# A change to a kernel

A Trainium2 kernel in Tile for eight cores. Each change is traced through the code before it is run; then its result is given, and at the end why.

## The inputs

From the reference program:

~~~python
kernel_name = 'mk_flamingo_gated_d1_seqx_r4_a84ed0'
~~~

The reference program's inputs, by name, type and shape, before any split over the cores:

~~~text
x: bfloat16 [1, 2048, 256]
ctx_768: bfloat16 [1, 1601, 192]
g_xattn: bfloat16 [1]
g_ffn: bfloat16 [1]
L0_xattn_Wq: bfloat16 [256, 256]
L0_xattn_bq: bfloat16 [256]
L0_xattn_Wk: bfloat16 [192, 256]
L0_xattn_bk: bfloat16 [256]
L0_xattn_Wv: bfloat16 [192, 256]
L0_xattn_bv: bfloat16 [256]
L0_xattn_W1: bfloat16 [256, 512]
L0_xattn_b1: bfloat16 [512]
L0_xattn_W2: bfloat16 [512, 256]
L0_xattn_b2: bfloat16 [256]
L0_ffn_Wg: bfloat16 [256, 16]
L0_ffn_bg: bfloat16 [16]
L0_ffn_w1: bfloat16 [16, 256, 256]
L0_ffn_b1: bfloat16 [16, 1]
L0_ffn_w2: bfloat16 [16, 256, 256]
L0_ffn_b2: bfloat16 [16, 1]
L0_ffn_w3: bfloat16 [16, 256, 256]
L0_ffn_b3: bfloat16 [16, 1]
~~~

## The kernel

This version passes the check below. Parts that the changes do not touch are left out, as marked.

~~~python
import concourse.tile as tile
from concourse import bass
from concourse import mybir
from concourse.kernels.custom_comms.mesh import tile_mesh_allgather_device
F32 = mybir.dt.float32
BF16 = mybir.dt.bfloat16
I32 = mybir.dt.int32
ALU = mybir.AluOpType
ACT = mybir.ActivationFunctionType
AX = mybir.AxisListType
GROUPS = [list(range(8))]
NTOK = 256
# ... lines 13 to 22 left out
class CountingPE:
    def __init__(self, pe):
        self.pe, self.cols = pe, 0.0
    def matmul(self, out, lhsT, rhs, **kw):
# ... lines 27 to 29 left out
        self.cols += n * lhsT.shape[0] / 128
        return self.pe.matmul(out, lhsT=lhsT, rhs=rhs, **kw)
    def transpose(self, out, in_, ident):
        self.cols += in_.shape[0] * in_.shape[0] / 128
# ... lines 34 to 36 left out
def robust(tc, nc, ins, out, P, Q):
    V, S, G, T = nc.vector, nc.scalar, nc.gpsimd, nc.tensor
    C = 64
    with (
        tc.sbuf_pool(name="r_const", bufs=1) as cp,
        tc.sbuf_pool(name="r_work", bufs=1) as wp,
        tc.sbuf_pool(name="r_rot", bufs=3) as rp,
        tc.psum_pool(name="r_ps", bufs=2) as pp,
    ):
# ... lines 46 to 48 left out
        ctx = ins["ctx_768"][0]
        nc.scalar.dma_start(out=ctx_sb[:, 0:4, :], in_=ctx[0:512].rearrange("(k p) d -> p k d", p=128))
# ... lines 51 to 58 left out
        nc.sync.dma_start(out=ctx_sb[:, 4:12, :], in_=ctx[512:1536].rearrange("(k p) d -> p k d", p=128))
        nc.sync.dma_start(out=ctx_sb[0:65, 12, :], in_=ctx[1536:1601])
# ... lines 61 to 103 left out
        G.affine_select(out=idf[:], in_=idf[:], compare_op=ALU.not_equal, fill=1.0, base=0,
# ... lines 105 to 121 left out
        G.affine_select(out=smask[:], in_=smask[:], compare_op=ALU.is_ge, fill=0.0, base=0,
                        pattern=[[-16, 8], [0, 8]], channel_multiplier=1)
        G.affine_select(out=smask[:], in_=smask[:], compare_op=ALU.is_ge, fill=0.0, base=15,
# ... lines 125 to 167 left out
        tp = pp.tile([128, 2, 256], BF16, tag="r_sm", name="r_tpq")
# ... lines 169 to 173 left out
        qp = pp.tile([128, 2, 256], F32, tag="r_sm", name="r_qp")
# ... lines 175 to 187 left out
        for c in range(4):
            k0, k1 = 4 * c, min(4 * c + 4, KT)
            n = min(NKEY, k1 * 128) - k0 * 128
            tA = pp.tile([128, 2, 512], BF16, tag="r_sm", name="r_tA")
# ... lines 192 to 198 left out
            for j in range(2):
                kp = pp.tile([128, 512], F32, tag="r_sm", name="r_kp")
# ... lines 201 to 205 left out
            for k in range(k0, k1):
                kn = min(128, NKEY - k * 128)
                vp = pp.tile([128, 256], F32, tag="r_sm", name="r_vp")
# ... lines 209 to 217 left out
        for t in range(2):
            for h in range(NH):
                j, a, b = h // 8, h % 8 // 2, h % 2
                for c in range(4):
                    n = min(512, NKEY - 512 * c)
                    mp = pp.tile([128, 512], F32, tag="r_sm", name="r_mp")
# ... lines 224 to 239 left out
        def scores(us):
            sc = pp.tile([128, 3, 512], F32, tag="r_big", name="r_sc")
# ... lines 242 to 253 left out
        def pv(us, pt):
            for i, (j, k, a) in enumerate(us):
                kn = min(128, NKEY - k * 128)
                if j not in accs:
                    accs[j] = pp.tile([128, 2, 256], F32, tag="r_sm", name="r_acc")
# ... lines 259 to 264 left out
        def normalize(j):
            sm = wp.tile([128, 2, 256], F32, name=f"sums{j}")
            V.stream_shuffle(out=sm[:], in_=accs[j][:], mask=shuf)
            V.reciprocal(sm[:], sm[:])
            V.tensor_tensor(out=aT[:, 2 * j : 2 * j + 2, :], in0=accs[j][:], in1=sm[:], op=ALU.mult)
# ... lines 270 to 280 left out
        hp = pp.tile([128, 4, 256], F32, tag="r_big", name="r_hp")
# ... lines 282 to 288 left out
        yp = pp.tile([128, 2, 256], F32, tag="r_sm", name="r_yp")
# ... lines 290 to 304 left out
        tpf = pp.tile([128, 2, 256], F32, tag="r_sm", name="r_tpf")
# ... lines 306 to 309 left out
        lp = pp.tile([128, 256], F32, tag="r_sm", name="r_lp")
# ... lines 311 to 359 left out
        np_ = pp.tile([128, 8], F32, tag="r_sm", name="r_np_")
# ... lines 361 to 374 left out
        slot = wp.tile([128, 256], F32, name="r_slot")
        V.tensor_tensor(out=slot[:], in0=cum[:], in1=msk[:], op=ALU.mult)
        tps = pp.tile([128, 2, 2, 16], F32, tag="r_sm", name="r_tps")
# ... lines 378 to 396 left out
        vps = pp.tile([128, 8, 2], F32, tag="r_sm", name="r_vps")
# ... lines 398 to 404 left out
        for c in range(2):
            cs = slice(512 * c, 512 * c + 512)
            gp = pp.tile([128, 2, 512], F32, tag="r_big", name="r_gp")
# ... lines 408 to 413 left out
            src = xs
            for l, dst in ((0, h1), (1, h2)):
                lp_ = pp.tile([128, 2, 512], F32, tag="r_big", name="r_lp_")
                for m in range(2):
                    T.matmul(lp_[:, m, :], lhsT=ones[:], rhs=ebr[:, l, 8 * c : 8 * c + 8, :].rearrange("p e s -> p (e s)"),
                             start=True, stop=False, skip_group_check=True)
                for e in range(8):
                    for m in range(2):
                        for k in range(2):
                            T.matmul(lp_[:, m, 64 * e : 64 * e + 64],
                                     lhsT=we[l][:, 8 * c + e, k, m * 128 : m * 128 + 128],
                                     rhs=src[:, k, 512 * c + 64 * e : 512 * c + 64 * e + 64],
                                     start=False, stop=(k == 1), skip_group_check=True)
                S.activation(dst[:, :, cs], lp_[:], ACT.Relu)
                src = dst
            y3 = pp.tile([128, 4, 256], F32, tag="r_big", name="r_y3")
            for e in range(8):
                for k in range(2):
                    T.matmul(y3[64 * (e % 2) : 64 * (e % 2) + 64, e // 2, :],
                             lhsT=h2[:, k, 512 * c + 64 * e : 512 * c + 64 * e + 64],
                             rhs=we[2][:, 8 * c + e, k, :], start=(k == 0), stop=(k == 1), skip_group_check=True)
            for i in range(4):
                I = 4 * c + i
                V.tensor_scalar(out=yS[:, I, :], in0=y3[:, i, :], scalar1=b3c[:, I : I + 1], scalar2=vs[:, I : I + 1],
                                op0=ALU.add, op1=ALU.mult)
            stp = pp.tile([128, 4, 256], BF16, tag="r_sm", name="r_stp")
            for i in range(4):
                for t in range(2):
                    T.transpose(stp[:, i, t * 128 : t * 128 + 128],
                                Sb[:, t, 8 * c + 2 * i : 8 * c + 2 * i + 2, :].rearrange("p e s -> p (e s)"), idb[:])
            S.copy(ST[:, 4 * c : 4 * c + 4, :], stp[:])
        op = pp.tile([128, 2, 256], F32, tag="r_sm", name="r_op")
        res = wp.tile([128, 2, 256], BF16, name="r_res")
        for t in range(2):
            for i in range(8):
                T.matmul(op[:, t, :], lhsT=ST[:, i, t * 128 : t * 128 + 128], rhs=yS[:, i, :],
                         start=(i == 0), stop=(i == 7), skip_group_check=True)
            V.scalar_tensor_tensor(out=res[:, t, :], in0=op[:, t, :], scalar=tg[:, 1:2], in1=x1[:, t, :],
                                   op0=ALU.mult, op1=ALU.add)
        every = wp.tile([128, 8, 512], BF16, name="r_every")
        tile_mesh_allgather_device(tc, every[:], res[:].rearrange("p t d -> p (t d)"), "R p f -> S p R f", replica_groups=GROUPS)
        nc.sync.dma_start(out=out[0].rearrange("(r t p) d -> p r t d", r=8, p=128),
                          in_=every[:].rearrange("p r (t d) -> p r t d", t=2))
def kernel(tc, ins, outs):
    nc = tc.nc
    out = outs[0]
    ins = {k: v[tuple(slice(None) for _ in v.shape)] for k, v in ins.items()}
    P = "L0_xattn_"
    Q = "L0_ffn_"
    with tc.sbuf_pool(name="flag", bufs=1) as fp:
        flag = fp.tile([1, 1], I32, name="flag")
        fast(tc, nc, ins, out, P, Q, flag)
        rv = nc.values_load(flag[0:1, 0:1], min_val=0, max_val=1)
        with tc.If(rv > 0):
            robust(tc, nc, ins, out, P, Q)
def fast(tc, nc, ins, out, P, Q, flag):
    V, S, G, T = nc.vector, nc.scalar, nc.gpsimd, CountingPE(nc.tensor)
    S.preload_act_table_set("natural_log_exp_and_others")
    KT, NKEY = 5, 4 * 128 + 65
    with (
        tc.sbuf_pool(name="const", bufs=1) as cp,
        tc.sbuf_pool(name="work", bufs=1) as wp,
        tc.sbuf_pool(name="rot", bufs=3) as rp,
        tc.manual_schedule(),
    ):
        x_sb = wp.tile([128, 2, 256], BF16, name="x_sb")
        ctx_sb = wp.tile([128, KT, 192], BF16, name="ctx_sb")
        ctx = ins["ctx_768"][0]
        wk = wp.tile([96, 2, 256], BF16, name="wk")
        wv = wp.tile([96, 2, 256], BF16, name="wv")
        wq = wp.tile([128, 2, 256], BF16, name="wq")
        bqr = wp.tile([128, 256], BF16, name="bqr")
        V.memset(bqr[:], 0.0)
        def load_ctx(eng, k0, k1):
            eng.dma_start(out=ctx_sb[:, k0:k1, :], in_=ctx[128 * k0 : 128 * k1].rearrange("(k p) d -> p k d", p=128))
        nc.sync.dma_start(out=x_sb[:], in_=ins["x"][0].rearrange("(t p) d -> p t d", p=128))
        load_ctx(S, 0, 2)
        nc.sync.dma_start(out=wk[:], in_=ins[P + "Wk"].rearrange("(k p) d -> p k d", p=96))
        S.dma_start(out=wq[:], in_=ins[P + "Wq"].rearrange("(k p) d -> p k d", p=128))
        nc.sync.dma_start(out=bqr[0:1], in_=ins[P + "bq"].unsqueeze(0))
# ... lines 494 to 506 stand in the diff
        V.memset(onb[:], 1.0)
        epsc = cp.tile([128, 1], F32, name="epsc")
        V.memset(epsc[:], EPS)
        ctT = wp.tile([96, 2, KT * 128], BF16, name="ctT")
        vA = wp.tile([128, KT, NH, 17], BF16, name="vA")
        G.memset(vA[:, :, :, 16:17], 1.0)
        kvs = wp.tile([128, 256 + 272], BF16, name="kvs")
        kvr = wp.tile([128, 8, 256 + 272], BF16, name="kvr")
        G.memset(kvs[:, 256:528].rearrange("p (h d) -> p h d", d=17)[:, :, 16:17], 1.0)
        par_i = cp.tile([128, 2], I32, name="par_i")
        par = cp.tile([128, 2], F32, name="par")
        gx_b = wp.tile([128, 2], BF16, name="gx_b")
        nc.sync.dma_start(out=gx_b[:, 0:1], in_=ins["g_xattn"].partition_broadcast(128))
        nc.sync.dma_start(out=gx_b[:, 1:2], in_=ins["g_ffn"].partition_broadcast(128))
        w1f = wp.tile([128, 2, 512], BF16, name="w1f")
        nc.sync.dma_start(out=w1f[:], in_=ins[P + "W1"].rearrange("(k p) d -> p k d", p=128))
        bvc = wp.tile([128, 2], BF16, name="bvc")
        nc.sync.dma_start(out=bvc[:], in_=ins[P + "bv"].rearrange("(k p) -> p k", p=128))
        b1r = wp.tile([1, 512], BF16, name="b1r")
        nc.sync.dma_start(out=b1r[:], in_=ins[P + "b1"].unsqueeze(0))
        w2f = wp.tile([128, 4, 256], BF16, name="w2f")
        nc.sync.dma_start(out=w2f[:], in_=ins[P + "W2"].rearrange("(k p) d -> p k d", p=128))
        b2r = wp.tile([1, 256], BF16, name="b2r")
        nc.sync.dma_start(out=b2r[:], in_=ins[P + "b2"].unsqueeze(0))
        wg_b = wp.tile([128, 2, 16], BF16, name="wg_b")
        nc.sync.dma_start(out=wg_b[:], in_=ins[Q + "Wg"].rearrange("(k p) e -> p k e", p=128))
        eb = wp.tile([1, 2, 16], BF16, name="eb")
        nc.sync.dma_start(out=eb[:, 0, :], in_=ins[Q + "b1"].rearrange("e o -> o e"))
        nc.sync.dma_start(out=eb[:, 1, :], in_=ins[Q + "b2"].rearrange("e o -> o e"))
        eb3 = wp.tile([128, 16], BF16, name="eb3")
        nc.sync.dma_start(out=eb3[:], in_=ins[Q + "b3"].rearrange("e o -> (e o)").partition_broadcast(128))
        we = [wp.tile([128, NE, 2, 256], BF16, name="e" + n) for n in ("w1", "w2", "w3")]
        idf = cp.tile([128, 128], F32, name="idf")
        G.tensor_copy(idf[:], idb[:])
        tri = cp.tile([128, 128], BF16, name="tri")
        G.affine_select(out=tri[:], in_=onb[:, 0:128], compare_op=ALU.is_ge, fill=0.0, base=0,
                        pattern=[[1, 128]], channel_multiplier=-1)
        def blockmask(name, n, w):
            t = cp.tile([128, n], F32, name=name)
            G.memset(t[:], 1.0)
            G.affine_select(out=t[:], in_=t[:], compare_op=ALU.is_ge, fill=0.0, base=0,
                            pattern=[[-w, n]], channel_multiplier=1)
            G.affine_select(out=t[:], in_=t[:], compare_op=ALU.is_ge, fill=0.0, base=w - 1,
                            pattern=[[w, n]], channel_multiplier=-1)
            return t
        smask = blockmask("smask", 8, 16)
        vm = blockmask("vm", 4, 32)
        blk = cp.tile([128, 2, 16], BF16, name="blk")
        G.memset(blk[:], 0.0)
        for j in range(2):
            G.tensor_copy(blk[:, j, 8 * j : 8 * j + 8], smask[:])
        iot = cp.tile([128, 25], F32, name="iot")
        G.iota(iot[:], pattern=[[1, 25]], base=0, channel_multiplier=0, allow_small_or_imprecise_dtypes=True)
        io1 = cp.tile([128, C], BF16, name="io1")
        G.iota(io1[:], pattern=[[1, C]], base=1, channel_multiplier=0, allow_small_or_imprecise_dtypes=True)
        send = wp.tile([128, 28], F32, name="send")
        G.memset(send[:], 0.0)
        G.memset(send[:, 0:1], 3.0e38)
        esum = cp.tile([128, 16], BF16, name="esum")
        tg = cp.tile([128, 2], F32, name="tg")
        ge = cp.tile([128, 2], F32, name="ge")
        b1g = cp.tile([128, 512], BF16, name="b1g")
        b2g = cp.tile([128, 256], BF16, name="b2g")
        G.memset(b1g[:], 0.0)
        G.memset(b2g[:], 0.0)
        w2g = cp.tile([128, 4, 256], BF16, name="w2g")
        b3c = cp.tile([128, 4], F32, name="b3c")
        b3t = cp.tile([128, 4, 4], F32, name="b3t")
        ebr = cp.tile([128, 2, 2, 8, C], BF16, name="ebr")
        G.memset(ebr[:], 0.0)
        wg = cp.tile([128, 2, 16], F32, name="wg")
        wgc = cp.tile([128, 2, 16], F32, name="wgc")
        xnT = wp.tile([128, 2, 2, 128], BF16, name="xnT")
        qbd = wp.tile([128, 2, 2, 2, 128], BF16, name="qbd")
        kT = wp.tile([128, 2, KT * 128], BF16, name="kT")
        x1 = wp.tile([128, 2, 256], F32, name="x1")
        xb = wp.tile([128, 2, 256], BF16, name="xb")
        lgr = wp.tile([128, 2, 8, 16], F32, name="lgr")
        lgt = lgr[:, :, 0, :]
        lg = wp.tile([128, 2, 24 + 128], F32, name="lg")
# ... lines 587 to 606 left out
        with tc.psum_pool(name="ps", bufs=2) as pp:
            def sm(shape, dt, name):
                return pp.tile(shape, dt, tag="sm", name=name, bufs=1)
            def big(shape, dt, name):
                return pp.tile(shape, dt, tag="sc", name=name, bufs=3)
            class QHalf:
# ... lines 613 to 620 left out
                def trans(self):
                    tp = sm([128, 2, 128], BF16, "tpq")
# ... lines 623 to 625 left out
                def proj(self, j):
                    t = self.t
                    js = slice(j * 128, j * 128 + 128)
                    qp = sm([128, 128], F32, "qp")
                    T.matmul(qp[:], lhsT=bqr[:, js], rhs=onb[:, 0:128], start=True, stop=False)
                    for d in range(2):
                        T.matmul(qp[:], lhsT=wq[:, d, js], rhs=xnT[:, d, t, :], start=False, stop=(d == 1))
                    V.tensor_tensor(out=qbd[:, t, j], in0=qp[:].unsqueeze(1).to_broadcast([128, 2, 128]),
                                    in1=par[:].unsqueeze(2).to_broadcast([128, 2, 128]), op=ALU.mult)
            def warm(dst, n, start=True):
                w = dst.shape[-1]
                while n >= 64:
                    c = int(min(w, n))
                    T.matmul(dst[:, 0:c], lhsT=onb[:, 0:128], rhs=onb[:, 0:c], start=start, stop=True,
                             skip_group_check=True)
                    n -= c
            class KV:
# ... lines 643 to 646 left out
                def trans(self, part=None, act=False):
# ... lines 648 to 650 left out
                    if part != 1:
                        if act:
                            self.tA = big([96, 2, 512], BF16, "tA0")
                        else:
                            self.tA = sm([96, 2, 512], BF16, "tA")
# ... lines 656 to 667 left out
                def key(self, j, act=False, kp=None):
                    kp = sm([128, 512], F32, "kp") if kp is None else kp
                    for d in range(2):
                        T.matmul(kp[:, 0 : self.n], lhsT=wk[:, d, j * 128 : j * 128 + 128], rhs=ctT[:, d, self.cs],
                                 start=(d == 0), stop=(d == 1))
                    if act:
                        S.copy(kT[:, j, self.cs], kp[:, 0 : self.n])
                    else:
                        V.tensor_copy(kT[:, j, self.cs], kp[:, 0 : self.n])
            def val(*ks):
                kn = min(128, NKEY - ks[-1] * 128)
                vp = sm([128, 2, 256], F32, "vp")
                for i, k in enumerate(ks):
                    for d in range(2):
                        T.matmul(vp[0:kn, i, :], lhsT=ctT[:, d, k * 128 : k * 128 + kn], rhs=wv[:, d, :],
                                 start=(d == 0), stop=(d == 1), skip_group_check=True)
                V.tensor_copy(vA[0:kn, ks[0] : ks[-1] + 1, :, 0:16],
                              vp[0:kn, 0 : len(ks)].rearrange("p i (h d) -> p i h d", d=16))
            ownT = wp.tile([96, 2, 128], BF16, name="ownT")
            def own_trans():
                tA = sm([96, 2, 128], BF16, "tAo")
                for d in range(2):
                    T.transpose(tA[:, d, :], ctx_own[:, 96 * d : 96 * d + 96], idb[:])
                V.tensor_copy(ownT[:], tA[:])
            def own_key():
                kp = sm([128, 2, 128], F32, "kpo")
# ... lines 694 to 698 left out
            def own_val():
                vp = sm([128, 256], F32, "vpo")
# ... lines 701 to 705 left out
            def own_send():
# ... lines 707 to 734 left out
            spare = {}
            avq = []
            def scores(n, hf, us):
                sc = big([128, 2, 4, 128], F32, "sc")
                kn = 65 if us[0][0] == 6 else 128
                for h in range(2):
                    for i, (kp, j, a) in enumerate(us):
                        k, jj = (2 * kp + h, j) if kp < 6 else (12, h)
                        T.matmul(sc[0:kn, i, 2 * h : 2 * h + 2, :],
                                 lhsT=key_of(k, jj, a),
                                 rhs=qbd[32 * a : 32 * a + 32, hf, jj], start=True, stop=True, skip_group_check=True)
                pt = rp.tile([128, 2, 4, 128], BF16, name="pt", bufs=8)
                S.activation(pt[0:kn, 0 : len(us)], sc[0:kn, 0 : len(us)], ACT.Exp, scale=0.25)
                avq.append((hf, us, pt, kn))
            def av():
                hf, us, pt, kn = avq.pop(0)
                first = False
                for i, (kp, j, a) in enumerate(us):
                    for h in range(2):
                        k, jj = (2 * kp + h, j) if kp < 6 else (12, h)
                        if hf not in accs:
                            full = pp.tile([128, 512], F32, tag="acc", name="acc", bufs=1)
                            accs[hf] = full[:, 0 : NH * 17].rearrange("p (h d) -> p h d", d=17)
                            spare[hf] = full[:, NH * 17 : 512]
                            first = True
                        for b in range(2):
                            hd = 8 * jj + 2 * a + b
                            T.matmul(accs[hf][:, hd, :], lhsT=pt[0:kn, i, 2 * h + b, :], rhs=val_of(k, kn, hd),
                                     start=first, stop=False, skip_group_check=True)
                            first = False
            class Tail:
# ... lines 766 to 769 left out
                    self.at = rp.tile([128, NH, 16], BF16, name="at")
# ... lines 771 to 773 left out
                def norm(self):
                    acc = accs[self.t]
                    V.reciprocal(self.rcp[:], acc[:, :, 16:17])
                    V.tensor_tensor(out=self.at[:], in0=acc[:, :, 0:16], in1=self.rcp[:].to_broadcast([128, NH, 16]),
                                    op=ALU.mult)
                def trans(self):
                    ap_ = sm([128, 2, 128], BF16, "ap_")
# ... lines 781 to 783 left out
                def hidden(self, h, act, hp=None):
                    hp = sm([128, 2, 128], F32, "hp") if hp is None else hp.rearrange("p (i k) -> p i k", i=2)
# ... lines 786 to 797 left out
                def out_tok(self, part):
                    t = self.t
                    if part == 0 and t == 0:
                        self.yp = sm([128, 256], F32, "yp")
# ... lines 802 to 811 left out
                def out_dim_x(self):
                    for d in range(2):
                        ds = slice(d * 128, d * 128 + 128)
                        T.matmul(self.yT[:, d, :], lhsT=x_sb[:, self.t, ds], rhs=idb[:], start=(d == 0), stop=False,
                                 skip_group_check=True)
                        T.matmul(self.yT[:, d, :], lhsT=b2g[:, ds], rhs=onb[:, 0:128], start=False, stop=False,
                                 skip_group_check=True)
                def out_dim(self, d, act):
                    t = self.t
                    if d == 0 and t == 0:
                        self.yT = sm([128, 2, 128], F32, "yT")
                        self.out_dim_x()
                    yT = self.yT
                    ds = slice(d * 128, d * 128 + 128)
                    for m in range(4):
                        T.matmul(yT[:, d, :], lhsT=w2g[:, m, ds], rhs=self.hT[:, m, :], start=False, stop=(m == 3),
# ... lines 828 to 835 left out
                def logits(self):
                    lp = sm([128, 16], F32, "lp")
# ... lines 838 to 841 left out
                def spread(self):
                    lr = sm([128, 128], F32, "lr")
# ... lines 844 to 862 left out
                S.activation(ge[:], ge[:], ACT.Exp)
            def gate_c():
                V.tensor_scalar(out=ge[:], in0=ge[:], scalar1=1.0, scalar2=None, op0=ALU.add)
                V.reciprocal(ge[:], ge[:])
                V.tensor_scalar(out=tg[:], in0=ge[:], scalar1=-2.0, scalar2=1.0, op0=ALU.mult, op1=ALU.add)
                V.tensor_scalar(out=b2g[0:1], in0=b2r[:], scalar1=tg[0:1, 0:1], scalar2=None, op0=ALU.mult)
            def setup_w2():
                V.tensor_scalar(out=w2g[:], in0=w2f[:], scalar1=tg[:, 0:1], scalar2=None, op0=ALU.mult)
            def setup_b1():
                bp = sm([1, 512], F32, "bp")
                for d in range(2):
                    T.matmul(bp[:], lhsT=bvc[:, d : d + 1], rhs=w1f[:, d, :], start=(d == 0), stop=(d == 1))
                V.tensor_tensor(out=b1g[0:1], in0=bp[:], in1=b1r[:], op=ALU.add)
            def setup_wg():
                V.tensor_copy(wg[:], wg_b[:])
                wgm = sm([128, 16], F32, "wgm")
                for d in range(2):
                    T.matmul(wgm[:], lhsT=onb[:, 0:128], rhs=wg_b[:, d, :], start=(d == 0), stop=(d == 1))
                V.scalar_tensor_tensor(out=wgc[:], in0=wgm[:].unsqueeze(1).to_broadcast([128, 2, 16]),
                                       scalar=-1.0 / 256, in1=wg[:], op0=ALU.mult, op1=ALU.add)
            def setup_small():
                with nc.allow_low_precision("0 and 1"):
                    V.tensor_reduce(out=esum[:], in_=idb[:].rearrange("p (s e) -> p e s", e=16), axis=AX.X, op=ALU.add)
                V.tensor_tensor(out=b3t[:], in0=eb3[:].rearrange("p (i e) -> p i e", e=4),
                                in1=vm[:].unsqueeze(1).to_broadcast([128, 4, 4]), op=ALU.mult)
                V.tensor_reduce(out=b3c[:], in_=b3t[:], axis=AX.X, op=ALU.add)
                for h in range(2):
                    for l in range(2):
                        hh = h if l == 0 else 1 - h
                        V.tensor_copy(ebr[0:1, h, l], eb[:, l, 8 * hh : 8 * hh + 8].unsqueeze(2).to_broadcast([1, 8, C]))
            sqk = wp.tile([128, 2, KT * 128], BF16, name="sqk")
            sqo = wp.tile([128, 256], BF16, name="sqo")
            sqq = wp.tile([128, 2, 2, 2, 128], BF16, name="sqq")
            nkq = wp.tile([128, 2, 16], F32, name="nkq")
            def squares():
                G.memset(sqk[:, :, NKEY:], 0.0)
                for j in range(2):
                    G.tensor_tensor(out=sqk[:, j, 0:NKEY], in0=kT[:, j, 0:NKEY], in1=kT[:, j, 0:NKEY], op=ALU.mult)
                G.tensor_tensor(out=sqo[:], in0=kvs[:, 0:256], in1=kvs[:, 0:256], op=ALU.mult)
                G.tensor_tensor(out=sqq[:], in0=qbd[:], in1=qbd[:], op=ALU.mult)
            def norm_k():
                np_ = sm([128, KT + 1, 16], F32, "nkp")
                for i in range(KT + 1):
                    for j in range(2):
                        sq = sqk[:, j, 128 * i : 128 * i + 128] if i < KT else sqo[:, 128 * j : 128 * j + 128]
                        T.matmul(np_[:, i, :], lhsT=sq, rhs=blk[:, j, :], start=(j == 0), stop=(j == 1),
                                 skip_group_check=True)
                V.tensor_reduce(out=nkq[:, 0, :], in_=np_[:].rearrange("p i e -> p e i"), axis=AX.X, op=ALU.max)
            def norm_q():
                np_ = sm([128, 2, 16], F32, "nqp")
                for t in range(2):
                    for i in range(4):
                        T.matmul(np_[:, t, :], lhsT=sqq[:, t, i // 2, i % 2, :], rhs=blk[:, i // 2, :],
                                 start=(i == 0), stop=(i == 3), skip_group_check=True)
                V.tensor_reduce(out=nkq[:, 1, :], in_=np_[:].rearrange("p t e -> p e t"), axis=AX.X, op=ALU.max)
            def norm_send():
                np_ = sm([16, 2, 128], F32, "nkT")
                for i in range(2):
                    T.transpose(np_[:, i, :], nkq[:, i, :], idf[:])
                V.tensor_reduce(out=send[0:16, 26:28], in_=np_[:], axis=AX.X, op=ALU.max)
            q0, q1 = QHalf(0), QHalf(1)
            kv = [KV(c) for c in range(2)]
            q0.stats()
            V.tensor_scalar(out=par_i[:, 1:2], in0=pi[:], scalar1=4, scalar2=1,
                            op0=ALU.logical_shift_right, op1=ALU.bitwise_and)
            V.tensor_copy(par[:, 1:2], par_i[:, 1:2])
            V.tensor_scalar(out=par[:, 0:1], in0=par[:, 1:2], scalar1=-1.0, scalar2=1.0, op0=ALU.mult, op1=ALU.add)
            wm0 = big([128, 2, 512], F32, "wm0")
            warm(wm0[:, 0, :], 2560)
            q0.ln.rstd()
            q0.apply()
            kv[0].trans(act=True)
            warm(wm0[:, 0, 0:128], 256)
            q0.trans()
            warm(wm0[:, 0, 0:128], 256)
            kv[0].key(0, act=True, kp=wm0[:, 1, :])
            q0.proj(0)
            full = [(kp, j, a) for kp in range(6) for j in range(2) for a in range(4)]
            short = [(6, 0, a) for a in range(4)]
            seq = []
# ... lines 943 to 951 stand in the diff
                22: [setup_small], 23: [norm_k], 24: [norm_q], 25: [norm_send],
            }
            bg1 = {
                2: [t0.norm], 4: [t0.trans], 6: [lambda: t0.hidden(0, False)],
                8: [lambda: t0.hidden(1, False)], 10: [lambda: t0.out_tok(0)], 11: [lambda: t0.out_tok(1)],
                12: [t0.keep], 13: [lambda: t0.out_dim(0, False)], 14: [lambda: t0.out_dim(1, False)],
                15: [t0.ln.rstd_a], 16: [t0.ln.rstd_b], 17: [t0.logits],
# ... lines 959 to 964 stand in the diff
                scores(n, hf, us)
                local = n if hf == 0 else n - n0
                if hf == 0:
                    lag = 6 if n < 8 else 5 if n < 10 else 4 if n < 12 else 3
                else:
                    lag = 3 if local < 23 else 2 if local < 25 else 1
                while len(avq) > lag:
# ... lines 972 to 984 stand in the diff
            wmt = big([128, 2, 512], F32, "wmt")
            yy = big([128, 2, 512], F32, "yy")
            zz = big([128, 2, 512], F32, "zz")
            t1.yp = yy[:, 0, 0:256]
            t1.norm()
            t1.out_tok_x()
            warm(wmt[:, 0, :], 768)
            t1.trans()
            t1.yT = pp.tile([128, 2, 128], F32, tag="acc", name="yT1", bufs=1)
            t1.out_dim_x()
            warm(wmt[:, 0, :], 256)
            t1.hidden(0, False, zz[:, 0, 0:256])
            t1.hidden(1, True, zz[:, 1, 0:256])
            warm(wmt[:, 0, :], 128)
            t1.out_tok(0)
            t1.out_tok(1)
            t1.ln.rstd_a()
            t1.out_dim(0, True)
            t1.out_dim(1, True)
            t1.ln.rstd_b()
            warm(wmt[:, 0, :], 512)
            t1.logits()
            warm(wmt[:, 0, :], 256)
            t1.spread()
            warm(wmt[:, 0, :], 512 * 7)
            t1.sort(0)
            V.tensor_scalar(out=nmx[:], in0=send[:, 1:2], scalar1=-1.0, scalar2=None, op0=ALU.mult)
            junk = rp.tile([128, 2, 128], F32, name="junk")
            S.activation(junk[:], lg[:, :, 24:152], ACT.Exp, bias=nmx[:], accum_out=send[:, 25:26])
            t1.sort(1)
            t1.sort(2)
            own3 = wp.tile([128, 3, 8], F32, name="own3")
            own = wp.tile([128, 3], F32, name="own")
            with tc.collective(replica_groups=GROUPS, shared_outs=[recv[:]], sems=1) as cc:
                cc.remote_dma_broadcast_einops(recv[:], send[:], remote_sem=cc.sems[0], repeat="R p f -> S p R f")
                V.tensor_tensor(out=own3[:], in0=send[:, 1:25].rearrange("p (j s) -> p j s", s=8),
                                in1=smask[:].unsqueeze(1).to_broadcast([128, 3, 8]), op=ALU.mult)
                V.tensor_reduce(out=own[:], in_=own3[:], axis=AX.X, op=ALU.add)
                t1.keep()
                t1.lnx()
                cc.wait_inc(cc.sems[0], 16, acquire=[recv[:]])
        with tc.psum_pool(name="px", bufs=8, reuse_waits="tile") as px:
            def bank(shape, dt, name):
                return px.tile(shape, dt, tag="b", name=name)
            cnt = wp.tile([128, 3], F32, name="cnt")
            selc = wp.tile([128, 3], F32, name="selc")
            selb = wp.tile([128, 1], BF16, name="selb")
            oh = wp.tile([16, 25], F32, name="oh")
            thr = wp.tile([16, 1], F32, name="thr")
            mk = wp.tile([128, 2, 16], BF16, name="mk")
            rk = wp.tile([128, 2, 16], BF16, name="rk")
            Sb = wp.tile([128, 2, 16, C], BF16, name="Sb")
            gm = wp.tile([16, 1], F32, name="gm")
            ngm = wp.tile([16, 1], F32, name="ngm")
            w8 = wp.tile([16, 8], F32, name="w8")
            w8j = wp.tile([16, 8], F32, name="w8j")
            den = wp.tile([16, 1], F32, name="den")
            lden = wp.tile([16, 1], F32, name="lden")
            cc_ = wp.tile([16, 1], F32, name="cc_")
            pa = wp.tile([128, 2, 16], F32, name="pa")
            prb = wp.tile([128, 2, 16], BF16, name="prb")
            xs = wp.tile([128, 2, 512], BF16, name="xs")
            h1 = wp.tile([128, 2, 512], BF16, name="h1")
            h2 = wp.tile([128, 2, 512], BF16, name="h2")
            ST = wp.tile([128, 4, 256], BF16, name="ST")
            yS = wp.tile([128, 4, 256], BF16, name="yS")
            vt = wp.tile([128, 4, 4], F32, name="vt")
            vs = wp.tile([128, 4], F32, name="vs")
            b3v = wp.tile([128, 4], F32, name="b3v")
            l24s = wp.tile([128, 8], F32, name="l24s")
            l24 = wp.tile([128, 1], F32, name="l24")
            cnt4 = wp.tile([128, 1], F32, name="cnt4")
            fl1 = wp.tile([128, 1], F32, name="fl1")
            flm = wp.tile([128, 2], F32, name="flm")
            flb = wp.tile([128, 1], BF16, name="flb")
            res = [wp.tile([128, 256], BF16, name=f"res{t}") for t in range(2)]
            every = [wp.tile([128, 8, 256], BF16, name=f"every{t}") for t in range(2)]
            lps = {}
            def bias(h):
                for m in range(2):
# ... lines 1065 to 1121 left out
            warm(wmx, 512 * 5)
# ... lines 1123 to 1130 left out
            warm(wmx, 512)
# ... lines 1132 to 1138 left out
            warm(wmx, 512)
# ... lines 1140 to 1143 left out
            warm(wmx, 512)
# ... lines 1145 to 1204 left out
~~~

## The check

Each version is built for the chip and then run in the instruction-level simulator with its race detector on. The run must end, and the outputs must be finite and agree with the reference within bounds. A version can fail by a data race, a semaphore race, a deadlock, NaN or inf, wrong values, a read of memory that it has not written, or a refusal by the build. The simulator fills memory that was never written with NaN and refuses most reads of bytes that still belong to an earlier tile. Tile gives a tile its slot at its first write; tiles of one tag take their slots in the order in which the code first writes them, while other ready work may be reordered; a deadlock over slots is found when the kernel is built.

## Change 1, to the kernel above

~~~diff
--- before.py
+++ after.py
@@ -494,13 +494,13 @@
         nc.sync.dma_start(out=wv[:], in_=ins[P + "Wv"].rearrange("(k p) d -> p k d", p=96))
         load_ctx(nc.sync, 2, 4)
         nc.sync.dma_start(out=ctx_sb[0:65, 4, :], in_=ctx[1536:1601])
-        pid = nc.sync.partition_id()
-        ctx_own = wp.tile([128, 192], BF16, name="ctx_own")
-        nc.sync.dma_start(out=ctx_own[:], in_=ctx[bass.ds(pid * 128 + 512, 128)])
         idb = cp.tile([128, 128], BF16, name="idb")
         G.memset(idb[:], 0.0)
         G.affine_select(out=idb[:], in_=idb[:], compare_op=ALU.not_equal, fill=1.0, base=0,
                         pattern=[[-1, 128]], channel_multiplier=1)
+        pid = G.partition_id()
+        ctx_own = wp.tile([128, 192], BF16, name="ctx_own")
+        G.dma_start(out=ctx_own[:], in_=ctx[bass.ds(pid * 128 + 512, 128)])
         pi = cp.tile([128, 1], I32, name="pi")
         G.iota(pi[:], pattern=[[0, 1]], base=0, channel_multiplier=1)
         onb = cp.tile([128, 512], BF16, name="onb")
@@ -943,9 +943,11 @@
             for hf, part in ((0, full[0:16] + short + full[16:]), (1, short + full)):
                 seq += [(hf, part[i : i + 2]) for i in range(0, len(part), 2)]
             t0, t1 = Tail(0), Tail(1)
+            def fill():
+                warm(wma, 384)
             bg0 = {
-                1: [lambda: q0.proj(1), lambda: kv[0].key(1), own_trans], 2: [own_key, own_val, own_send],
-                3: [kv[1].trans, lambda: kv[1].key(0)], 4: [lambda: kv[1].key(1)], 5: [lambda: val(0, 1)],
+                1: [lambda: q0.proj(1), fill, lambda: kv[0].key(1), fill], 2: [own_trans, fill, own_key, fill, own_val, own_send, fill],
+                3: [kv[1].trans, fill, fill, fill, lambda: kv[1].key(0), fill], 4: [lambda: kv[1].key(1), fill], 5: [lambda: val(0, 1), fill],
                 6: [lambda: val(2, 3)], 7: [lambda: val(4)], 8: [q1.stats], 9: [own_recv, q1.ln.rstd_a],
                 10: [q1.ln.rstd_b], 12: [q1.apply], 14: [q1.trans, gate_a], 15: [lambda: q1.proj(0), gate_b],
                 16: [lambda: q1.proj(1), gate_c], 18: [setup_w2], 19: [squares], 20: [setup_wg], 21: [setup_b1],
@@ -959,6 +961,7 @@
                 18: [t0.spread], 19: [lambda: t0.sort(0)], 20: [lambda: t0.sort(1)],
                 21: [lambda: t0.sort(2)], 22: [t0.lnx],
             }
+            wma = pp.tile([128, 512], F32, tag="acc", name="wma", bufs=1)
             n0 = sum(1 for hf, _ in seq if hf == 0)
             want = T.cols
             for n, (hf, us) in enumerate(seq):
@@ -972,13 +975,12 @@
                     av()
                 for f in (bg0 if hf == 0 else bg1).get(local, ()):
                     f()
-                want = max(want + 904 * 1.2, T.cols - 200)
+                want = max(want + 904 * (1.5 if n < 9 else 1.2), T.cols - 200)
                 if T.cols < want:
-                    if hf in spare:
-                        warm(spare[hf], want - T.cols, start=False)
+                    if spare:
+                        warm(spare.get(hf, spare[0]), want - T.cols, start=False)
                     else:
-                        wm = sm([128, 512], F32, "wm")
-                        warm(wm, want - T.cols)
+                        warm(wma, want - T.cols)
             assert local >= max(bg1), local
             while avq:
                 av()
~~~

### Trace

1. The diff, hunk by hunk.
 - Hunk 1: `pid` and the `ctx_own` load ([128,192] BF16) move from `nc.sync` to `G`, now after the two instructions that make `idb`.
 - Hunk 2: new helper `fill()` issues `warm(wma, 384)`. Fills enter `bg0` trips 1 to 5, and `own_trans` moves from trip 1 to trip 2.
 - Hunk 3: new PSUM tile `wma` [128,512] F32, tag `acc`, `bufs=1`.
 - Hunk 4: `want` grows by 904*1.5 while n < 9. Idle warm matmuls go to `spare.get(hf, spare[0])` or to `wma`. The `sm` tile `wm` goes away.

2. Hunk 1, operands. `pid = G.partition_id()` puts the value on the engine that issues `G.dma_start(... ctx[bass.ds(pid * 128 + 512, 128)])`. For pid 0 the rows are 512..639; for pid 7 they are 1408..1535, below the 1601 rows that `ctx[1536:1601]` implies. Does the queue matter for dtype? The Trainium skill's DMA page says plain copies may go through either descriptor generator and that casts need GpSimd. The old load ran on SP, so it had no cast, and none appears now. The destination is SBUF, so no PSUM is touched by GpSimd. No other printed line names `pid`; lines 587 to 606 and 707 to 734 are left out.

3. Hunk 1, readiness. The first printed reader of `ctx_own` is `T.transpose(tA[:, d, :], ctx_own[:, 96 * d : 96 * d + 96], idb[:])` in `own_trans`. The tile is written once, before that reader in the code, and Tile places a wait on the DMA's full completion. A later landing only stalls PE. The neighbours on G are `affine_select` on `idb` before and `iota` on `pi` after, on other bytes. The DMA has no input that waits on PE, so no cycle starts here.

4. Hunk 2, names. `fill` closes over `wma`, which is assigned after `bg0` but before the `for n` loop that calls it, so the name is bound at the call. `warm` takes `dst.shape[-1]` = 512, c = int(min(512, 384)) = 384, and writes `wma[:, 0:384]` with `start=True`. 384 fp32 columns fit one bank. The operands `onb[:, 0:128]` and `onb[:, 0:384]` are written by `V.memset(onb[:], 1.0)` long before.

5. Hunk 2, order of the moved work. Does any score need what `own_trans` feeds earlier than trip 2? `own_key` and `own_val` come after `own_trans` in trip 2, as does `own_send`. Trips n = 0..7 take `full[0:16]`, which is kp 0 and 1, k = 0..3; n = 8, 9 take `short`, k = 12; n = 10 starts kp 2, and `own_recv` stands at trip 9. Trip n = 2 is the first with j = 1, and `q0.proj(1)` and `kv[0].key(1)` are still in trip 1. `val(0, 1)` at trip 5 precedes the first `av` (step 6). The producers keep their places before their readers. The single `sm` slot sees `tAo`, `kpo`, `vpo` in sequence; the printed evacuation of `tAo` is inside `own_trans`, and a fill between them takes no `sm` slot.

6. Hunk 3, the single `acc` slot. Suspicion: is `wma` written after `accs[0]` takes the slot, which would make each wait for the other? `accs[0]` is first written in the first `av()`. The lag is 6 for n < 8. After `scores`, `avq` holds 1 at n = 0, 6 at n = 5, 7 at n = 6; so `av()` first runs at n = 6. The fills stand in trips 1 to 5. The idle warm at n = 0..5 finds `spare` empty and takes `wma`; at n = 6 `av()` precedes it, so `spare[0]` exists and the branch goes there. The last `wma` write is thus at n = 5 at the latest, and its release precedes the first write of `full`. Both are PE writes, and `wma` has no reader that must finish. The cycle does not form.

7. Written bits on the handover. The first matmul of `av` on `accs[0]` has `start=first` true; the Trainium skill's PSUM page says such a matmul clears bits over its whole bank in the quadrants it writes. All 128 partitions are written, so the bits that `wma` left are gone, and later `start=False` matmuls overwrite first and then add. The ones from `wma` cannot leak into the 272 accumulator columns.

8. Hunk 4, the second half. There are 48 + 4 = 52 units, 26 pairs per half, so n0 = 26. At n = 25 the lag is 3 and three half-0 entries stay queued. Local 0 consumes n = 23, local 1 n = 24, local 2 n = 25. `spare` holds only key 0 there, so `spare.get(1, spare[0])` gives columns 272..511 of `accs[0]`. Is that tile still live? `accs[1]` is created when n = 26's entry is popped, at local 3, before that trip's warm. From then on `spare[1]` exists. So no warm touches `accs[0]` after its successor takes the slot. The default `spare[0]` is evaluated each time, but the branch runs only when it exists.

9. The sharp spot is local 2: `t0.norm` reads `acc[:, :, 0:16]` and `acc[:, :, 16:17]` on VectorE, then the warm writes columns 272..511 of the same bank. Disjoint columns do not help: the PSUM page makes two engines on one bank and quadrant a collision. Tile, however, orders same-bank accesses of two engines within one tensor, and both are views of `full`. PE waits for `norm`, which waits only on the half-0 `av` matmuls already issued. The order is one way, so there is neither collision nor cycle. The warm has `start=False`, so it clears no bits; its values are sums of ones, finite and unread.

10. The rest. `full` at local 3 waits for `norm` and that warm, both earlier in the code. Later `yT1` of tag `acc` follows `t1.norm`, and the warms there go to `wmt`. Removing `wm` drops only writes that nobody read. PSUM banks stay at 1 for `sm`, 3 x 2 for `sc`, 1 for `acc`: 8 in all. The 1.5 factor changes only how many warm matmuls are issued; the branch on `spare` does not depend on it.

11. Weighing. No semaphore is written by hand in the changed code, and no result-bearing value changes. The riskiest new access is the warm into `spare[0]` at local 2 beside `t0.norm`; Tile's bank ordering within `full`, with `accs[1]` first written at local 3, closes it. What remains is an unseen use of `pid` in the omitted lines. The forecast is a pass.

Verdict before the run: it passes the check (chance of passing: 88 in 100).

### Result

The version passed the check.

## Why change 1 passed

A near version deadlocked:

~~~text
concourse.bass_interp.DeadlockException: Deadlock detected!
Tile acc_398 (needed by I-399, InstMatmult from kernel.py::31) is waiting for a slot of tag 'acc' (without tag= or offset=, a tile's tag is its name) of pool 'ps' (bufs=1); all of that tag's slots are held by wma_285.
If the tiles on a line above must be live at the same time, raise bufs= for their tag or give some of them another tag.
Core 0, ins I-400, InstMatmult from kernel.py::31 deadlocked waiting for instruction I-399, InstMatmult from kernel.py::31 to start in instruction I-400
[cut]
~~~

From that version to this one:

~~~diff
--- before.py
+++ after.py
@@ -978,6 +978,6 @@
                 want = max(want + 904 * (1.5 if n < 9 else 1.2), T.cols - 200)
                 if T.cols < want:
-                    if hf in spare:
-                        warm(spare[hf], want - T.cols, start=False)
+                    if spare:
+                        warm(spare.get(hf, spare[0]), want - T.cols, start=False)
                     else:
                         warm(wma, want - T.cols)
~~~

The weak place is the single slot of tag `acc` (`bufs=1`), which `wma`, then `accs[0]`, then `accs[1]` must hold in turn. A tile gives its slot up only after its last access. `av()` first runs at n = 6, because the lag is 6 and seven entries are queued then. So every write of `wma` must come before that.

`if spare:` with `spare.get(hf, spare[0])` ensures it. From n = 6 on `spare` is never empty, so `warm(wma, ...)` is reached at n = 5 at the latest, and the fills end in trip 5.

The near version tested `if hf in spare`. At the start of half 1 the dict holds only key 0, and `accs[1]` appears at local 3. An idle warm at local 0 to 2 therefore wrote `wma` again, behind `accs[0]` on TensorE.

The message fits: `acc_398`, needed by I-399, waits while `wma_285` holds the slot, and I-400 waits for I-399 to start. `acc_398` is `accs[0]`: tiles of one tag are first written in code order, and `accs[0]` is the one written next after `wma`. The late `wma` matmuls sit behind I-399, so the slot is never freed. The deciding rule, one slot per tag with `bufs=1` while `tc.manual_schedule()` keeps TensorE's matmuls in the order written, is in the code, and the message shows the one slot.

The trace in hindsight. The forecast was right. Step 6 decided it, with step 8 for half 1: 26 pairs per half, three entries carried over, `accs[1]` at local 3. Those counts hold.

Step 9 is false in "which waits only on the half-0 `av` matmuls already issued". Warms into `spare[0]` from n = 6 on, up to local 1, write the same bank of `full`, so under Tile's bank ordering `t0.norm` waits for those too. They are earlier in the code, so no cycle follows.

The result settles the doubt in steps 2 and 11 about an unseen use of `pid`, and shows no collision reported at local 2. The behaviour on a chip was not run.

To carry over. When a filler tile shares a `bufs=1` tag with accumulators, find its last write over every branch and both halves of the loop, and check that it comes before the next tile's first write.
